# A change to a kernel

A Trainium2 kernel in raw Bass. Each change is traced through the code before it is run; then its result is given, and at the end why.

## The inputs

From the reference program:

~~~python
kernel_name = 'mk_adaln_ffn_d2_seqx_r4_35e4f6'
~~~

The reference program's inputs, by name, type and shape:

~~~text
x: float32 [8, 256, 1024]
itok_B_1_14: int32 [8]
itok_B_1_7: int32 [8]
L0_cond_weight: float32 [16, 1024, 1024]
L0_ffn_gamma: float32 [1024]
L0_ffn_beta: float32 [1024]
L0_ffn_w1: float32 [1024, 1024]
L0_ffn_b1: float32 [1024]
L0_ffn_w3: float32 [1024, 1024]
L0_ffn_b3: float32 [1024]
L1_cond_weight: float32 [1024, 1024]
L1_cond_bias: float32 [1024]
L1_cond_lora_a_weights: float32 [8, 16, 1024]
L1_cond_lora_b_weights: float32 [8, 1024, 16]
L1_cond_scaling_factors: float32 [8]
L1_ffn_W_res: float32 [16, 1024]
L1_ffn_W_pre: float32 [4, 1024]
L1_ffn_W_post: float32 [4, 1024]
L1_ffn_H_res_base: float32 [4, 4]
L1_ffn_H_pre_base: float32 [4]
L1_ffn_H_post_base: float32 [4]
L1_ffn_gate: float32 [1]
L1_ffn_W_branch: float32 [256, 256]
~~~

## The kernel

This version passes the check below. Parts that the changes do not touch are left out, as marked.

~~~python
from contextlib import ExitStack
import concourse.bass as bass
from concourse import mybir
F32 = mybir.dt.float32
F32R = mybir.dt.float32r
BF16 = mybir.dt.bfloat16
F16 = mybir.dt.float16
I32 = mybir.dt.int32
ALU = mybir.AluOpType
ACT = mybir.ActivationFunctionType
AX = mybir.AxisListType
P = 128
LN_EPS = 1e-5
RMS_EPS = 1.1920929e-07
# ... lines 15 to 19 left out
SINKHORN = 50
def adaln_ffn(nc, x_tok, x_tr, cond_w, ids_cond, ids_lora, gamma, beta, w1, b1, w3, b3, base_w, base_w_nat,
              lora_a, lora_bt, lora_b_nat, bias_row, bias_col, scaling, head_w, head_base, gate, branch_w, out):
    NB, _, NTOK, D = x_tok.shape
    KC = D // P
    PAIRS = KC // 2
    S = NTOK * P
    NT = NB * NTOK
    H2 = D // 2
    NA, RANK = lora_bt.shape[0], lora_bt.shape[1]
    NS = 4
    C = D // NS
    NH = head_w.shape[2]
    NR = NS * NS
    LO, LZ = 2 * 32, 3 * 32
    VC = 32
    GROUP = NT // 2
    HG = GROUP // 2
# ... lines 38 to 41 left out
    TQ = P // NS
    SEL_BANK = 4
    BLK = 5
    CHAINS = NT // HG
# ... lines 46 to 52 stand in the diff
    c_dram = nc.dram_tensor("lorahead_scratch", (NA, RANK, NH), F32).ap()
    low_dram = nc.dram_tensor("stack_low_scratch", (NB * RANK + 1, D + NH), F32).ap()
    cb_dram = nc.dram_tensor("biashead_scratch", (1, NH), F32).ap()
    def wait(eng, sem, n):
        if isinstance(n, int) and n <= 0:
            return
        eng.wait_ge(sem, n)
    with ExitStack() as ctx:
# ... lines 61 to 89 left out
        def sem(name):
            return ctx.enter_context(nc.semaphore(name))
        PS = ctx.enter_context(nc.psum_tensor("PS", [P, 8, H2], F32))
        T_BANK, O_BANK, LL_BANK, LG_BANK = 4, 6, 6, 7
# ... lines 94 to 128 left out
        zall = sb("zall", [P, NT, NH], F32)
        hbase = sb("hbase", [P, NH], F32)
        ids = sb("ids", [1, 2, NB], I32)
        gate_c = sb("gate_c", [P, 4], F32)
        round_c = sb("round_c", [P, 2], F32)
# ... lines 134 to 166 left out
        xp = [sb(f"xp{t}", [P, C], F32) for t in range(NTOK)]
        xpT_hi = sb("xpT_hi", [P, NTOK, 2, P], F32R)
        xpT_lo = sb("xpT_lo", [P, NTOK, 2, P], F32R)
        over_w1 = sb("over_w1", [P, 334], F32)
        sq = sb("sq", [P, D], F32)
        hd = sb("hd", [P, 8, NTOK], F32)
        sm = sb("sm", [P, NTOK, 2, NS], F32)
        smr = sb("smr", [P, 3, NTOK * 2], F32)
        hp = sb("hp", [P, NT, 2, NS], F32)
        kmat = [sb(f"kmat{i}", [P, HG, NS, NS], F32) for i in range(CHAINS)]
        kmat_t = [sb(f"kmat_t{i}", [P, HG, NS, NS], F32) for i in range(CHAINS)]
        kprod = [sb(f"kprod{i}", [P, HG, NS, NS], F32) for i in range(CHAINS)]
        ksum = [sb(f"ksum{i}", [P, HG, NS], F32) for i in range(CHAINS)]
        ka = [sb(f"ka{i}", [P, HG, NS], F32) for i in range(CHAINS)]
        kb = [sb(f"kb{i}", [P, HG, NS], F32) for i in range(CHAINS)]
# ... lines 182 to 184 left out
        hz = sb("hz", [P, NTOK, NH], F32)
# ... lines 186 to 188 left out
        mask_r = sb("mask_r", [P, NS], F32)
        hsr = sb("hsr", [P, 2, 2, GROUP * NS, NS], F32)
        mask = sb("mask", [P, TQ], F32)
        br = sb("br", [P, NB, NTOK * C], F32)
        post = [sb(f"post{i}", [P, P, NS], F32) for i in range(2)]
        blk = [sb(f"blk{i}", [P, NS, TQ, NS], F32) for i in range(BLK)]
        def last_blk(i):
            return my[i % MIX][:, :, P * (i // MIX):P * (i // MIX + 1)].rearrange("p j (t q) -> p j t q", q=NS)
        hs = [sb(f"hs{g}", [P, NS, GROUP, NS], F32) for g in range(2)]
# ... lines 198 to 222 left out
        xt_done, xh_done, xl_done = sem("xt_done"), sem("xh_done"), sem("xl_done")
        a_ld, a_hi, a_lo, e_ld, e_hi, all_ld = sem("a_ld"), sem("a_hi"), sem("a_lo"), sem("e_ld"), sem("e_hi"), sem("all_ld")
# ... lines 225 to 231 stand in the diff
        sk_step, sk_exp = [sem(f"sk_step{i}") for i in range(CHAINS)], sem("sk_exp")
        k_step = [sem(f"k_step{i}") for i in range(CHAINS)]
        my_ld = [sem(f"my_ld{i}") for i in range(MIX)]
        o_st = [sem(f"o_st{i}") for i in range(MIX)]
        sel_set, mask_set = sem("sel_set"), sem("mask_set")
        hs_mm, hs_step, post_done, blk_done = sem("hs_mm"), sem("hs_sb"), sem("post_done"), sem("blk_done")
        pm_done, pm_ev, nblk_done, fm_done = sem("pm_done"), sem("pm_ev"), sem("nblk_done"), sem("fm_done")
        nx_ld = [sem(f"nx_ld{i}") for i in range(LAST)]
# ... lines 240 to 246 stand in the diff
        NW = 2 * KC
        NST = 3 * KC
# ... lines 249 to 251 left out
        G_OPS = 3
        HD_OPS = 14
# ... lines 254 to 264 stand in the diff
        def _(sp):
            sp.dma_start(ids[0:1, 0, :], ids_cond).then_inc(ids_ld, 16)
# ... lines 267 to 273 left out
            def load_w_only(s, pr):
# ... lines 275 to 277 left out
                else:
                    wait(sp, l0_pair, (s - 1) * PAIRS + pr + 1)
# ... lines 280 to 386 left out
            def load_x1n(b, t):
                sp.wait_ge(x1_st[t], b * 16 + 16)
                wait(sp, xt_done, b * 4 + (2 * t - 2))
                sp.dma_start(x1n[t][:, :], x1_dram[bass.ds(NTOK * b + t, 1), :, :].rearrange("a p n -> (a p) n")
                             ).then_inc(x1n_ld[t], 16)
            def load_lora(b):
                a = sp.value_load(ids[0:1, 1, bass.ds(b, 1)], min_val=0, max_val=NA - 1)
                wait(sp, a_lo, b)
                sp.dma_start(a_st[:, :, :], lora_a[bass.ds(a, 1), :, :, :].rearrange("a p c r -> (a p) c r")).then_inc(a_ld, 16)
                wait(sp, e_hi, b)
                sp.dma_start(estage[32:32 + RANK, :], low_dram[RANK * b:RANK * (b + 1), :]).then_inc(e_ld, 16)
                for r in (0, 64):
                    sp.dma_start(estage[r:r + RANK, 0:D], lora_bt[bass.ds(a, 1), :, :].rearrange("a r n -> (a r) n")).then_inc(e_ld, 16)
                    sp.dma_start(estage[r:r + RANK, D:D + NH], c_dram[bass.ds(a, 1), :, :].rearrange("a r n -> (a r) n")).then_inc(e_ld, 16)
# ... lines 401 to 407 stand in the diff
                if not first:
                    store_y(b - 1)
                if not last:
                    for t in range(NTOK):
                        load_x1n(b + 1, t)
                    load_lora(b + 1)
# ... lines 414 to 479 left out
        def _(pool):
# ... lines 481 to 483 left out
            nc.gpsimd.affine_select(out=ident[:, :], in_=ident[:, :], compare_op=ALU.not_equal, fill=1.0,
                                    base=0, pattern=[[-1, P]], channel_multiplier=1).then_inc(id_set, 1)
# ... lines 486 to 509 left out
            def lora_lo(b):
                pool.wait_ge(a_hi, b + 1)
                nc.gpsimd.tensor_tensor(av_lo[:, :, 0:RANK], a_st[:, :, :], av_hi[:, :, 0:RANK],
                                        ALU.subtract).then_inc(a_lo, 1)
# ... lines 514 to 517 left out
            nc.gpsimd.memset(es[:, :].bitcast(F32), 0.0)
            nc.gpsimd.memset(ls[:, :].bitcast(F32), 0.0).then_inc(b_zero, 1)
# ... lines 520 to 527 stand in the diff
                act.wait_ge(wld[pr], pair_loads(GUEST - 1, pr) + 16)
                if pr == PAIRS - 1:
                    act.wait_ge(all_st, 64)
                nc.scalar.activation(w_hi[pr][:, :, :], w_raw[pr][:, :, :], ACT.Copy).then_inc(whi_done, 1)
            def evac_stage(m):
                wq = (w1q, w3q)[m // KC]
                act.wait_ge(st_T, m + 1)
                nc.scalar.activation(wq[:, :, (m % KC) * P:(m % KC + 1) * P],
                                     PS[:, stage_bank(m), :].bitcast(F16).rearrange("p (c n) -> p c n", c=KC),
                                     ACT.Identity, bias=round_c[:, 1:2]).then_inc(st_ev, 1)
            def evac_scales(w, v):
                act.wait_ge(sc_mm, w + 1)
                nc.scalar.activation(vecs[:, v, :].rearrange("p (b n) -> p b n", b=2), PS[:, O_BANK:O_BANK + 2, :],
                                     ACT.Copy).then_inc(sc_ev, 1)
# ... lines 542 to 546 left out
            def statistics(s, t):
# ... lines 548 to 552 left out
                nc.scalar.activation(ln_sq(s, t)[:, :], hbuf[t][:, :], ACT.Square, bias=lnst[:, t, 0:1],
                                     accum_out=lnst[:, t, 10:11]).then_inc(ln_stat, 1)
# ... lines 555 to 569 left out
            def evac_T(s, t, which):
                done, ev = (t1_done, e1_done) if which == 1 else (t3_done, e3_done)
# ... lines 572 to 648 left out
            def evac_xT(b, t):
                for h in range(2):
                    act.wait_ge(xt_done, 4 * b + 2 * t + h + 1)
                    wait(act, l1_done, 4 * (b - 1) + 2 * t + 2)
                    nc.scalar.activation(xT_hi[:, 4 * h:4 * h + 4, t * P:(t + 1) * P],
                                         PS[:, T_BANK + h, :].rearrange("p (c n) -> p c n", c=4), ACT.Copy).then_inc(xh_done, 1)
# ... lines 655 to 707 left out
            def lora_hi(b):
                act.wait_ge(a_ld, 16 * (b + 1))
                wait(act, ll_done, b)
                nc.scalar.activation(av_hi[:, :, 0:RANK], a_st[:, :, :], ACT.Copy).then_inc(a_hi, 1)
            def stack_hi(b):
                act.wait_ge(e_ld, 16 * 7 * (b + 1))
                wait(act, l1_done, 4 * b)
                wait(act, lg_done, b)
                nc.scalar.activation(es[0:LZ, :], estage[:, :], ACT.Copy, scale=e_scale[:, 0:1]).then_inc(e_hi, 1)
            def evac_ll(b):
                act.wait_ge(ll_done, b + 1)
                nc.scalar.activation(fbuf[:, :], PS[:, LL_BANK, 0:S], ACT.Copy)
                nc.scalar.activation(ls[0:RANK, :], PS[0:RANK, LL_BANK, 0:S], ACT.Copy)
                nc.scalar.activation(ls[32:32 + RANK, :], PS[0:RANK, LL_BANK, 0:S], ACT.Copy).then_inc(f_done, 1)
            def evac_y(b, t):
                for h in range(2):
# ... lines 724 to 737 stand in the diff
                nc.scalar.activation(br[:, b, :], PS[:, LL_BANK, 0:NTOK * C], ACT.Copy).then_inc(br_ev, 1)
            def selectors():
                for r in range(NS):
                    ins = nc.scalar.activation(sel[:, :, r], ident[:, :], ACT.Copy)
                ins.then_inc(sel_set, 1)
# ... lines 743 to 749 stand in the diff
            gelu(NB - 2, 1)
            quant1(NB - 1, 0)
# ... lines 752 to 758 left out
            quant2(NB - 1, 0)
            evac_T(NB - 1, 0, 3)
# ... lines 761 to 802 stand in the diff
                nc.scalar.activation(hr, hr, ACT.Exp).then_inc(sk_exp, 1)
            def post_block(n, tile):
                wait(act, pm_done, n - 1)
                for q in range(NS):
                    ins = nc.scalar.activation(post[n % 2][:, :, q], ident[:, :], ACT.Copy, scale=hp[:, tile, 1, q:q + 1])
                ins.then_inc(post_done, 1)
            def mix_block(k):
                act.wait_ge(mask_set, 1)
                act.wait_ge(hs_step, 2 * (k // HG + 1))
                if k >= BLK:
                    act.wait_ge(pm_done, unit(k - BLK) + 1)
                for j in range(NS):
                    for q in range(NS):
                        ins = nc.scalar.activation(blk[k % BLK][:, j, :, q], mask[:, :], ACT.Copy,
                                                   scale=hs[k // GROUP][:, j, k % GROUP, q:q + 1])
                ins.then_inc(blk_done, 1)
            step_b(0, first=True)
            act.wait_ge(gate_step, 1)
            nc.scalar.activation(gate_c[:, 2:3], gate_c[:, 1:2], ACT.Exp).then_inc(gate_exp, 1)
# ... lines 822 to 829 stand in the diff
                nc.scalar.activation(to[:, :, :].rearrange("p (b j) c -> p b (j c)", b=2), PS[:, b:b + 2, :],
# ... lines 831 to 837 stand in the diff
            evac_mix(1, mr[1])
            post_block(3, MIXED + 1)
            evac_xp(NB - 1)
# ... lines 841 to 868 left out
        def _(pe):
# ... lines 870 to 1042 left out
            def x_transposes(b, t):
                pe.wait_ge(x1n_ld[t], 16 * (b + 1))
                for h in range(2):
# ... lines 1046 to 1051 left out
                    for c in range(4):
                        tr = pe.transpose(PS[:, T_BANK + h, c * P:(c + 1) * P],
# ... lines 1054 to 1067 left out
            def base(b, t, h, part=range(KC)):
                if isinstance(b, int) and b == 0:
                    pe.wait_ge(l0_evac, NTOK * (NB - 1) + t + 1)
                else:
                    pe.wait_ge(y_ev, b * 4 + (2 * t + h - 3))
                pe.wait_ge(xl_done, 4 * b + 2 * t + 2)
                for c in part:
                    for xx, ws in ((xT_hi, w_hi), (xT_hi, w_lo), (xT_lo, w_hi)):
                        pe.matmul(PS[:, 2 * t + h, :], xx[:, c, t * P:(t + 1) * P],
                                  ws[c // 2][:, c % 2, h * H2:(h + 1) * H2],
                                  start=(c == 0 and xx is xT_hi and ws is w_hi), stop=False)
            def low_rank(b, t, h):
                pe.wait_ge(ls_done, b + 1)
                pe.wait_ge(e_hi, b + 1)
# ... lines 1082 to 1088 stand in the diff
                    mm = pe.matmul(PS[:, LG_BANK, t * NH:(t + 1) * NH], ls[:, t * P:(t + 1) * P], es[:, D:D + NH],
# ... lines 1090 to 1099 stand in the diff
                pe.wait_ge(wb_split, 2)
                pe.wait_ge(xpl_done, b + 1)
                for t in range(NTOK):
                    for c in range(2):
                        for xx, ws in ((xpT_hi, wb_hi), (xpT_hi, wb_lo), (xpT_lo, wb_hi)):
                            mm = pe.matmul(PS[:, LL_BANK, t * C:(t + 1) * C], xx[:, t, c, :], ws[:, c, :],
                                           start=(c == 0 and xx is xpT_hi and ws is wb_hi), stop=(c == 1 and xx is xpT_lo))
                mm.then_inc(br_done, 1)
            def select(c):
                pe.wait_ge(sel_set, 1)
                pe.wait_ge(sk_step[c], SK_OPS)
                if c < 2:
                    pe.wait_ge(xl_done, 4 * NB)
                elif c == 2:
                    pe.wait_ge(br_ev, NB)
                else:
                    pe.wait_ge(xpl_done, NB)
                w = HG * NR
                for j in range(NS):
                    mm = pe.matmul(PS[:, SEL_BANK + c, j * w:(j + 1) * w],
# ... lines 1120 to 1138 stand in the diff
                    x_transposes(b + 1, 0)
                base(b, 1, 1)
                low_rank(b, 1, 1)
                if not last:
                    x_transposes(b + 1, 1)
# ... lines 1144 to 1181 left out
            def rest_part(n, tile, xs, done):
                if n < 2:
                    pe.wait_ge(y_ev, 4 * NB)
# ... lines 1185 to 1192 left out
                for j in range(NS):
                    mm = pe.matmul(region(n, j), pt[:, j * P:(j + 1) * P],
                                   br[:, tile // NTOK, (tile % NTOK) * C:(tile % NTOK + 1) * C], start=False, stop=(done and j % 2 == 1))
# ... lines 1196 to 1205 stand in the diff
                mm.then_inc(pm_done, 1)
            def last(i):
# ... lines 1208 to 1214 stand in the diff
                else:
                    pe.wait_ge(f_add, i - 1)
                for j in range(NS):
                    mm = pe.matmul(region(i, j), last_blk(i)[:, j, :, :].rearrange("p t q -> p (t q)"), ny[i][:, j, :],
# ... lines 1219 to 1238 stand in the diff
            branch(NB - 1)
            mix(2)
            mix(3)
            select(1)
            for k in range(HG, GROUP):
# ... lines 1244 to 1255 stand in the diff
        def _(dve):
            nc.vector.memset(round_c[:, 0:1], ROUND)
            nc.vector.memset(round_c[:, 1:2], -HALF).then_inc(ones_set, 1)
# ... lines 1259 to 1262 left out
            def quantise_stage(m):
# ... lines 1264 to 1267 left out
                for u in (m, m + 1):
                    dve.wait_ge(st_max, 2 * m + 1 + u - m)
                    nc.vector.tensor_scalar(wsc[:, 1, u:u + 1], wsc[:, 0, u:u + 1], 1.0 / QMAX, Q_FLOOR,
                                            ALU.mult, ALU.max).then_inc(st_max, 1)
# ... lines 1272 to 1386 left out
            def lo_xT(b, t):
                for h in range(2):
                    dve.wait_ge(xh_done, 4 * b + 2 * t + h + 1)
                    nc.vector.tensor_tensor(xT_lo[:, 4 * h:4 * h + 4, t * P:(t + 1) * P],
                                            PS[:, T_BANK + h, :].rearrange("p (c n) -> p c n", c=4),
                                            xT_hi[:, 4 * h:4 * h + 4, t * P:(t + 1) * P], ALU.subtract).then_inc(xl_done, 1)
            def step_a(s):
# ... lines 1394 to 1408 left out
                if s == HEADS_3:
                    dve.wait_ge(all_high, 4)
                    nc.vector.scalar_tensor_tensor(out=heads_in[:, :], in0=heads_in[:, :], scalar=all_scale[:, 0:1],
                                                   in1=heads_hi[:, :], op0=ALU.mult, op1=ALU.subtract).then_inc(all_low, 1)
# ... lines 1413 to 1418 left out
                step_a(s)
            def lo_stacks(b):
# ... lines 1421 to 1436 stand in the diff
                link(nc.vector.tensor_tensor(hd[:, 4, :], hd[:, 4, :], hd[:, 1, :], ALU.mult))
                link(nc.vector.tensor_scalar(hd[:, 4, :], hd[:, 4, :], -0.5, 1.5, ALU.mult, ALU.add))
                link(nc.vector.tensor_tensor(hd[:, 5, :], hd[:, 4, :], hd[:, 3, :], ALU.mult))
                dve.wait_ge(lg_done, b + 1)
                for t in range(NTOK):
                    nc.vector.scalar_tensor_tensor(out=hz[:, t, :], in0=PS[:, LG_BANK, t * NH:(t + 1) * NH],
                                                   scalar=hd[:, 5, t:t + 1], in1=hbase[:, :],
# ... lines 1444 to 1481 stand in the diff
            lo_xT(0, 1)
            scale_w1(NB - 2, 1)
# ... lines 1484 to 1497 left out
            def rows(v, n):
                return v.rearrange("p t (i o) -> p t i o", o=1).to_broadcast([P, n, NS, NS])
            def cols(v, n):
                return v.rearrange("p t (o j) -> p t o j", o=1).to_broadcast([P, n, NS, NS])
            def sinkhorn_start(c, between):
                part = slice(c % 2 * HG, (c % 2 + 1) * HG)
                z = zall[:, c * HG:(c + 1) * HG, 0:NR].rearrange("p t (i j) -> p t i j", i=NS)
                hr, sz, s0, s1 = chain_res(c), skz[:, part], ska[:, 0, part], ska[:, 1, part]
# ... lines 1506 to 1521 left out
                sk_link(nc.vector.tensor_reduce(s0, hr.rearrange("p t i j -> p t j i"), AX.X, ALU.add), 7)
                sk_link(nc.vector.reciprocal(s1, s0), 8)
                nc.vector.tensor_tensor(kmat[c][:, :, :, :], hr, cols(s1, HG), ALU.mult).then_inc(k_step[c], 1)
                nc.vector.tensor_tensor(kmat_t[c][:, :, :, :].rearrange("p t j i -> p t i j"), hr, cols(s1, HG),
# ... lines 1526 to 1611 stand in the diff
            step_b(1)
            gate_rest()
# ... lines 1614 to 1638 stand in the diff
                dve.wait_ge(pm_done, unit(GROUP + i) + 1)
                nc.vector.tensor_tensor(last_blk(i)[:, :, :, :],
                                        mask[:, :].rearrange("p (a t o) -> p a t o", a=1, o=1).to_broadcast([P, NS, TQ, NS]),
                                        hs[1][:, :, LAST + i, :].rearrange("p j (o q) -> p j o q", o=1).to_broadcast([P, NS, TQ, NS]), ALU.mult).then_inc(nblk_done, 1)
            def last_add(i):
                if i == LAST - 1:
                    for h in range(2):
                        dve.wait_ge(fm_done, LAST + h)
                        nc.vector.tensor_tensor(nr[i][:, 2 * h:2 * h + 2, :].rearrange("p j c -> p (j c)"),
                                                PS[:, 2 * (i % 2) + h, :],
                                                nr[i][:, 2 * h:2 * h + 2, :].rearrange("p j c -> p (j c)"), ALU.add).then_inc(f_add, 1)
# ... lines 1650 to 1667 left out
    I = {k: np.asarray(v) for k, v in inputs.items()}
# ... lines 1669 to 1712 left out
~~~

## The check

Each version is built for the chip and then run in the instruction-level simulator with its race detector on. The run must end, and the outputs must be finite and agree with the reference within bounds. A version can fail by a data race, a semaphore race, a deadlock, NaN or inf, wrong values, a read of memory that it has not written, or a refusal by the build. The simulator fills memory that was never written with NaN and refuses most reads of bytes that still belong to an earlier tile. The race detector takes semaphore waits and drains, with what follows from them, as order. Queue order serves between TensorE's matmuls and transposes, except in the row-tile case below; on another engine it does not order a compute instruction's write after an earlier compute instruction's read, whatever the distance. It also counts as data races, when nothing orders them, two engines on one PSUM bank and 32-partition quadrant, reads included; two matmuls from different row tiles of one tiling mode into one bank and quadrant; and two Pool instructions in which different Q7 cores both read or both write the same 16 partitions, the cores being counted from each operand's start partition. A wait on an engine's compute instruction covers its earlier compute instructions. Most reads of SBUF or PSUM bytes last written under another tensor's name are refused, padding included.

## Change 1, to the kernel above

~~~diff
--- before.py
+++ after.py
@@ -46,7 +46,7 @@
     LAST = HG
     MIXED = NT - LAST
     BY_ACT = (LAST - 1,)
-    BY_DVE = (1, 8, 9, 10, 11)
+    BY_POOL = (1, 8, 9, 10, 11)
     AHEAD = 2
     x1_dram = nc.dram_tensor("x1_scratch", (NT, P, D), F32).ap()
     y_dram = nc.dram_tensor("y_scratch", (NT, P, D), F32).ap()
@@ -225,7 +225,8 @@
         all_high, all_low, all_st = sem("all_high"), sem("all_low"), sem("all_st")
         ll_done, f_done, ls_done = sem("ll_done"), sem("f_done"), sem("ls_done")
         l1_done, lg_done, y_ev, ss_done = sem("l1_done"), sem("lg_done"), sem("y_ev"), sem("ss_done")
-        hd_step, hd_sqrt, hd_exp, xp_step = sem("hd_step"), sem("hd_sqrt"), sem("hd_exp"), sem("xp_step")
+        hd_step, hd_sqrt, hd_exp = sem("hd_step"), sem("hd_sqrt"), sem("hd_exp")
+        xp_at = [sem(f"xp_at{t}") for t in range(NTOK)]
         xpT_done, xph_done, xpl_done, br_done = sem("xpT_done"), sem("xph_done"), sem("xpl_done"), sem("br_done")
         br_ev = sem("br_ev")
         y_st = [sem(f"y_st{t}") for t in range(NTOK)]
@@ -240,7 +241,7 @@
         ny_ld = [sem(f"ny_ld{i}") for i in range(LAST)]
         f_add, ablk_done = sem("f_add"), sem("ablk_done")
         n_st = sem("n_st")
-        b_zero = sem("b_zero")
+        b_zero, pblk_done = sem("b_zero"), sem("pblk_done")
         gate_step, gate_exp = sem("gate_step"), sem("gate_exp")
         block = ctx.enter_context(nc.Block())
         B_LOADS = 6
@@ -254,11 +255,13 @@
         K_OPS = 6
         SK_OPS = 11
         STARTS = {2: 0, 4: 1, 6: 2}
-        SHARES = {2: (3, 3, 3, 3), 3: (3, 3, 2, 4), 4: (2, 3, 3, 3), 5: (3, 3, 3, 3), 7: (3, 3, 4, 0)}
-        FIRST_REST, SECOND_SHARES = 2, (4, 4)
+        SHARES = {2: (2, 3, 3, 3), 3: (3, 3, 3, 4), 4: (2, 3, 3, 4), 5: (3, 3, 3, 3), 7: (4, 3, 3, 0)}
+        FIRST_REST, SECOND_SHARES = (2, 0), (0, 2, 4, 4)
         WARM_ITERS, WARM_LAST = 3, 40
         def unit(k):
             return k if k < 2 else k + 2 if k < GROUP else k + LAST
+        def xp_bank(b):
+            return T_BANK + 1 if b == NB - 2 else LG_BANK
         def chain_res(c):
             return hres[c // 2][:, c % 2 * HG:(c % 2 + 1) * HG]
         @block.sync
@@ -401,7 +404,7 @@
                     sp.dma_start(e_scale[r:r + RANK, :], scaling[bass.ds(a, 1), :].to_broadcast([RANK, 1])).then_inc(e_ld, 16)
             def store_y(b):
                 for t in range(NTOK):
-                    sp.wait_ge(xp_step, 8 * b + 7 + t)
+                    sp.wait_ge(xp_at[t], NS * (b + 1))
                     sp.dma_start(y_dram[bass.ds(NTOK * b + t, 1), :, :].rearrange("a p n -> (a p) n"), y[t][:, :]
                                  ).then_inc(y_st[t], 16)
             def step_b(b, first=False, last=False):
@@ -520,8 +523,35 @@
             pool.wait_ge(b_zero, 1)
             nc.gpsimd.memset(ls[0:32, :].bitcast(F32), 1.0)
             nc.gpsimd.memset(ls[32:64, :].bitcast(F32), 1.0).then_inc(b_set, 1)
-            for b in range(NB):
-                lora_lo(b)
+            def gather(b, tiles):
+                pool.wait_ge(hd_step, HD_OPS * (b + 1) + (b == NB - 1))
+                wait(pool, xpT_done, b)
+                prod = sq[:, :].rearrange("p (r c) -> p r c", r=NS)
+                for t in tiles:
+                    nc.gpsimd.tensor_tensor(prod, y[t][:, :].rearrange("p (r c) -> p r c", r=NS),
+                                            hp[:, NTOK * b + t, 0, :].rearrange("p (r o) -> p r o", o=1).to_broadcast([P, NS, C]),
+                                            ALU.mult).then_inc(xp_at[t], 1)
+                    pool.wait_ge(xp_at[t], NS * b + 1)
+                    nc.gpsimd.tensor_tensor(sq[:, 0:H2], sq[:, 0:H2], sq[:, H2:D], ALU.add).then_inc(xp_at[t], 1)
+                    pool.wait_ge(xp_at[t], NS * b + 2)
+                    nc.gpsimd.tensor_tensor(xp[t][:, :], sq[:, 0:C], sq[:, C:H2], ALU.add).then_inc(xp_at[t], NS - 2)
+                    pool.wait_ge(xp_at[t], NS * (b + 1))
+            def mix_block(k):
+                pool.wait_ge(mask_set, 1)
+                pool.wait_ge(hs_step, 2 * (k // HG + 1))
+                if k >= BLK:
+                    pool.wait_ge(pm_done, unit(k - BLK) + 1)
+                nc.gpsimd.tensor_tensor(blk[k % BLK][:, :, :, :],
+                                        mask[:, :].rearrange("p (a t o) -> p a t o", a=1, o=1).to_broadcast([P, NS, TQ, NS]),
+                                        hs[k // GROUP][:, :, k % GROUP, :].rearrange("p j (o q) -> p j o q", o=1).to_broadcast([P, NS, TQ, NS]),
+                                        ALU.mult).then_inc(pblk_done, 1)
+            lora_lo(0)
+            for b in range(NB - 1):
+                lora_lo(b + 1)
+                gather(b, (1,))
+            gather(NB - 1, range(NTOK))
+            for k in BY_POOL:
+                mix_block(k)
         @block.scalar
         def _(act):
             def split_hi(pr):
@@ -724,14 +754,25 @@
                     act.wait_ge(l1_done, 4 * b + 2 * t + h + 1)
                     wait(act, y_st[t], 16 * b)
                     nc.scalar.activation(y[t][:, h * H2:(h + 1) * H2], PS[:, 2 * t + h, :], ACT.Copy).then_inc(y_ev, 1)
+            def square_half(b, t, h):
+                act.wait_ge(l1_done, 4 * b + 2 * t + h + 1)
+                act.wait_ge(ss_done, NTOK * b + t * (h + 1))
+                act.wait_ge(xp_at[1], NS * b)
+                nc.scalar.activation(sq[:, h * H2:(h + 1) * H2], PS[:, 2 * t + h, :], ACT.Square,
+                                     accum_out=hd[:, 7 * h, t:t + 1]).then_inc(ss_done, 1)
+            def evac_y_half(b, t, h):
+                act.wait_ge(l1_done, 4 * b + 2 * t + h + 1)
+                act.wait_ge(y_st[t], 16 * b)
+                nc.scalar.activation(y[t][:, h * H2:(h + 1) * H2], PS[:, 2 * t + h, :], ACT.Copy).then_inc(y_ev, 1)
             def square(b, t):
                 act.wait_ge(y_ev, 4 * b + 2 * t + 2)
+                wait(act, xp_at[1], NS * b)
                 nc.scalar.activation(sq[:, :], y[t][:, :], ACT.Square, accum_out=hd[:, 0, t:t + 1]).then_inc(ss_done, 1)
             def head_root(b):
-                act.wait_ge(hd_step, HD_OPS * b + 1)
+                act.wait_ge(hd_step, HD_OPS * b + (2 if b == NB - 1 else 1))
                 nc.scalar.activation(hd[:, 2, :], hd[:, 1, :], ACT.Sqrt).then_inc(hd_sqrt, 1)
             def head_exp(b):
-                act.wait_ge(hd_step, HD_OPS * b + 11)
+                act.wait_ge(hd_step, HD_OPS * b + (12 if b == NB - 1 else 11))
                 nc.scalar.activation(hp[:, NTOK * b:NTOK * (b + 1), :, :], sm[:, :, :, :], ACT.Exp).then_inc(hd_exp, 1)
             def evac_branch(b):
                 act.wait_ge(br_done, b + 1)
@@ -743,7 +784,7 @@
             def evac_xp(b):
                 act.wait_ge(xpT_done, b + 1)
                 wait(act, br_done, b)
-                nc.scalar.activation(xpT_hi[:, :, :, :], PS[:, LG_BANK, :].rearrange("p (t c n) -> p t c n", t=NTOK, c=2),
+                nc.scalar.activation(xpT_hi[:, :, :, :], PS[:, xp_bank(b), :].rearrange("p (t c n) -> p t c n", t=NTOK, c=2),
                                      ACT.Copy).then_inc(xph_done, 1)
             ln_root(NB - 1, 0)
             evac_T(NB - 2, 0, 3)
@@ -761,42 +802,52 @@
             gelu(NB - 1, 1)
             quant2(NB - 1, 1)
             evac_T(NB - 1, 1, 3)
-            def step_b(b, first=False, last=False):
+            def step_b(b, first=False):
                 stack_hi(b)
                 evac_ll(b)
-                if not first:
-                    evac_xp(b - 1)
                 if b in STARTS:
                     exponentials(STARTS[b])
                 if first:
                     evac_xT(1, 0)
+                else:
+                    evac_xp(b - 1)
                 evac_y(b, 0)
                 square(b, 0)
+                lora_hi(b + 1)
                 if not first:
                     evac_branch(b - 1)
-                if last:
-                    mix_block(0)
-                    post_block(0, 0)
-                    post_block(1, 1)
-                if not last:
-                    lora_hi(b + 1)
-                    if not first:
-                        evac_xT(b + 1, 0)
+                    evac_xT(b + 1, 0)
                 nc.scalar.activation(hd[:, 6, 0:1], round_c[:, 0:1], ACT.Sqrt)
                 evac_y(b, 1)
-                if not last:
-                    evac_xT(b + 1, 1)
+                evac_xT(b + 1, 1)
                 square(b, 1)
                 head_root(b)
                 head_exp(b)
+            def step_last(b):
+                stack_hi(b)
+                evac_ll(b)
+                for h in range(2):
+                    square_half(b, 0, h)
+                    evac_y_half(b, 0, h)
+                post_block(0, 0)
+                post_block(1, 1)
+                nc.scalar.activation(hd[:, 6, 0:1], round_c[:, 0:1], ACT.Sqrt)
+                square_half(b, 1, 0)
+                evac_y_half(b, 1, 0)
+                square_half(b, 1, 1)
+                head_root(b)
+                evac_y_half(b, 1, 1)
+                evac_xp(b - 1)
             act.wait_ge(b_ld, 16 * B_LOADS)
             nc.scalar.activation(wb_hi[:, :, :], wbst[:, :, :], ACT.Copy).then_inc(wb_split, 1)
             lora_hi(0)
-            def exponentials(c):
+            def exponentials(c, between=None):
                 part = slice(c % 2 * HG, (c % 2 + 1) * HG)
                 hr = chain_res(c)
                 act.wait_ge(sk_step[c], 2)
                 nc.scalar.activation(hr, skz[:, part], ACT.Exp, scale=INV_TAU).then_inc(sk_exp, 1)
+                if between:
+                    between(NB - 1)
                 act.wait_ge(sk_step[c], 3)
                 nc.scalar.activation(ska[:, 1, part], ska[:, 0, part], ACT.Ln).then_inc(sk_exp, 1)
                 act.wait_ge(sk_step[c], 6)
@@ -822,8 +873,10 @@
             selectors()
             for b in range(1, NB - 1):
                 step_b(b)
-            step_b(NB - 1, last=True)
-            exponentials(3)
+            step_last(NB - 1)
+            exponentials(3, head_exp)
+            mix_block(0)
+            evac_branch(NB - 2)
             def evac_mix(n, to):
                 act.wait_ge(pm_done, n + 1)
                 b = 2 * (n % 2)
@@ -831,7 +884,7 @@
                                      ACT.Copy).then_inc(pm_ev, 1)
             def mixed(k):
                 post_block(unit(k), k)
-                if k not in BY_DVE:
+                if k not in BY_POOL:
                     mix_block(k)
             evac_mix(0, mr[0])
             post_block(2, MIXED)
@@ -1082,7 +1135,7 @@
                 pe.matmul(PS[:, 2 * t + h, :], ls[:, t * P:(t + 1) * P], es[:, h * H2:(h + 1) * H2],
                           start=False, stop=True).then_inc(l1_done, 1)
             def heads(b):
-                wait(pe, xpl_done, b)
+                wait(pe, xpl_done, min(b, NB - 2))
                 for t in range(NTOK):
                     pe.matmul(PS[:, LG_BANK, t * NH:(t + 1) * NH], fbuf[:, t * P:(t + 1) * P], ident[:, VC:VC + NH],
                               start=True, stop=False)
@@ -1090,10 +1143,12 @@
                                    start=False, stop=True)
                 mm.then_inc(lg_done, 1)
             def branch_transposes(b):
+                if b == NB - 2:
+                    pe.wait_ge(xl_done, 4 * NB)
                 for t in range(NTOK):
-                    pe.wait_ge(xp_step, 8 * b + 7 + t)
+                    pe.wait_ge(xp_at[t], NS * (b + 1))
                     for c in range(2):
-                        tr = pe.transpose(PS[:, LG_BANK, (2 * t + c) * P:(2 * t + c + 1) * P], xp[t][:, c * P:(c + 1) * P],
+                        tr = pe.transpose(PS[:, xp_bank(b), (2 * t + c) * P:(2 * t + c + 1) * P], xp[t][:, c * P:(c + 1) * P],
                                           ident[:, :])
                 tr.then_inc(xpT_done, 1)
             def branch(b):
@@ -1120,19 +1175,17 @@
                                    sel[:, j * TQ:(j + 1) * TQ, :].rearrange("p t q -> p (t q)"),
                                    chain_res(c).rearrange("p t q r -> p (t q r)"), start=True, stop=True)
                 mm.then_inc(hs_mm, 1)
-            def step_b(b, first=False, last=False):
+            def step_b(b, last=False):
                 base(b, 0, 0)
                 low_and_heads(b)
-                if last:
-                    select(0)
-                if not first:
+                base(b, 0, 1)
+                if not last:
                     branch_transposes(b - 1)
-                base(b, 0, 1)
                 low_rank(b, 0, 0)
                 low_rank(b, 0, 1)
-                if not first:
+                base(b, 1, 0)
+                if not last:
                     branch(b - 1)
-                base(b, 1, 0)
                 low_rank(b, 1, 0)
                 heads(b)
                 if not last:
@@ -1196,10 +1249,10 @@
                 if done:
                     mm.then_inc(pm_done, 1)
             def mix_part(n, k):
-                if k in BY_DVE:
-                    pe.wait_ge(nblk_done, BY_DVE.index(k) + 1)
+                if k in BY_POOL:
+                    pe.wait_ge(pblk_done, BY_POOL.index(k) + 1)
                 else:
-                    pe.wait_ge(blk_done, k + 1 - sum(a < k for a in BY_DVE))
+                    pe.wait_ge(blk_done, k + 1 - sum(a < k for a in BY_POOL))
                 for j in range(NS):
                     mm = pe.matmul(region(n, j), blk[k % BLK][:, j, :, :].rearrange("p t q -> p (t q)"), my[k % MIX][:, j, :],
                                    start=False, stop=(j % 2 == 1))
@@ -1208,7 +1261,7 @@
                 if i in BY_ACT:
                     pe.wait_ge(ablk_done, BY_ACT.index(i) + 1)
                 else:
-                    pe.wait_ge(nblk_done, len(BY_DVE) + i + 1 - sum(a < i for a in BY_ACT))
+                    pe.wait_ge(nblk_done, i + 1 - sum(a < i for a in BY_ACT))
                 pe.wait_ge(ny_ld[i], 16)
                 if i < 2:
                     pe.wait_ge(pm_ev, NT - 1 + i)
@@ -1219,20 +1272,27 @@
                                    start=True, stop=True)
                     if j == NS - 1 or (i == LAST - 1 and j == 1):
                         mm.then_inc(fm_done, 1)
-            def keep_warm():
-                pe.wait_ge(hs_step, 4)
-                pe.wait_ge(k_step[2], 3 + K_OPS * (SINKHORN - 1 - WARM_ITERS))
+            def keep_warm(c):
+                pe.wait_ge(hs_step, 2 * c)
+                pe.wait_ge(k_step[c], 3 + K_OPS * (SINKHORN - 1 - WARM_ITERS))
                 for i in range(WARM_LAST):
                     pe.transpose(PS[:, SEL_BANK + i // 4 % 2, (i % 4) * P:(i % 4 + 1) * P], ident[:, :], ident[:, :])
-            def mix(k):
+            def mix_rest(k):
                 pe.wait_ge(my_ld[k % MIX], 32 * (k // MIX + 1))
                 rest_part(unit(k), k, mr[k % MIX], False)
+            def mix(k):
+                mix_rest(k)
                 mix_part(unit(k), k)
             def rest_only(n, i):
                 pe.wait_ge(nx_ld[i], 16)
                 rest_part(n, MIXED + i, nr[i], True)
-            mix(0)
-            mix(1)
+            branch_transposes(NB - 2)
+            select(0)
+            for k in range(2):
+                mix_rest(k)
+            branch(NB - 2)
+            for k in range(2):
+                mix_part(unit(k), k)
             rest_only(2, 0)
             branch_transposes(NB - 1)
             rest_only(3, 1)
@@ -1244,12 +1304,16 @@
                 mix(k)
             rest_only(10, 2)
             rest_only(11, 3)
-            keep_warm()
+            keep_warm(2)
             select(2)
-            for k in range(GROUP, MIXED - 1):
+            for k in range(GROUP, GROUP + 2):
+                mix_rest(k)
+            for k in range(GROUP, GROUP + 2):
+                mix_part(unit(k), k)
+            for k in range(GROUP + 2, MIXED):
                 mix(k)
+            keep_warm(3)
             select(3)
-            mix(MIXED - 1)
             for i in range(LAST):
                 last(i)
         @block.vector
@@ -1421,16 +1485,24 @@
                 dve.wait_ge(f_done, b + 1)
                 nc.vector.tensor_tensor(ls[LO:LO + RANK, :], PS[0:RANK, LL_BANK, 0:S], ls[0:RANK, :],
                                         ALU.subtract).then_inc(ls_done, 1)
-            def softmaxes(b):
+            def logits(b):
                 k = HD_OPS * b
                 n = [0]
                 def link(ins):
                     n[0] += 1
                     ins.then_inc(hd_step, 1)
                     dve.wait_ge(hd_step, k + n[0])
-                dve.wait_ge(ss_done, NTOK * (b + 1))
-                nc.vector.tensor_scalar(hd[:, 1, :], hd[:, 0, :], 1.0 / D, RMS_EPS, ALU.mult, ALU.add).then_inc(hd_step, 1)
-                n[0] += 1
+                if b < NB - 1:
+                    dve.wait_ge(ss_done, NTOK * (b + 1))
+                    nc.vector.tensor_scalar(hd[:, 1, :], hd[:, 0, :], 1.0 / D, RMS_EPS, ALU.mult, ALU.add).then_inc(hd_step, 1)
+                    n[0] += 1
+                else:
+                    dve.wait_ge(ss_done, NTOK * b + 3)
+                    link(nc.vector.tensor_scalar(hd[:, 1, :], hd[:, 0, :], 1.0 / D, RMS_EPS, ALU.mult, ALU.add))
+                    dve.wait_ge(ss_done, NTOK * b + 4)
+                    nc.vector.scalar_tensor_tensor(out=hd[:, 1, :], in0=hd[:, 7, :], scalar=1.0 / D, in1=hd[:, 1, :],
+                                                   op0=ALU.mult, op1=ALU.add).then_inc(hd_step, 1)
+                    n[0] += 1
                 dve.wait_ge(hd_sqrt, b + 1)
                 link(nc.vector.reciprocal(hd[:, 3, :], hd[:, 2, :]))
                 link(nc.vector.tensor_tensor(hd[:, 4, :], hd[:, 3, :], hd[:, 3, :], ALU.mult))
@@ -1444,38 +1516,38 @@
                                                    op0=ALU.mult, op1=ALU.add).then_inc(hd_step, 1)
                 n[0] += 2
                 dve.wait_ge(hd_step, k + n[0])
-                hl = hz[:, :, NR:NH].rearrange("p t (k i) -> p t k i", k=2)
                 nc.vector.tensor_copy(zall[:, NTOK * b:NTOK * (b + 1), :], hz[:, :, :]).then_inc(hd_step, 1)
                 n[0] += 1
+                return n, link
+            def part_maxima(b, n, link):
+                hl = hz[:, :, NR:NH].rearrange("p t (k i) -> p t k i", k=2)
                 link(nc.vector.tensor_reduce(smr[:, 0, :].rearrange("p (t k) -> p t k", t=NTOK), hl, AX.X, ALU.max))
                 nc.vector.tensor_tensor(sm[:, :, :, :], hl, smr[:, 0, :].rearrange("p (t k i) -> p t k i", t=NTOK, i=1)
                                         .to_broadcast([P, NTOK, 2, NS]), ALU.subtract).then_inc(hd_step, 1)
                 n[0] += 1
-                assert n[0] == 11
+            def part_sums(b, n, link):
                 dve.wait_ge(hd_exp, b + 1)
                 hb = hp[:, NTOK * b:NTOK * (b + 1), :, :]
                 link(nc.vector.tensor_reduce(smr[:, 1, :].rearrange("p (t k) -> p t k", t=NTOK), hb, AX.X, ALU.add))
                 link(nc.vector.reciprocal(smr[:, 2, :], smr[:, 1, :]))
                 link(nc.vector.tensor_tensor(hb, hb, smr[:, 2, :].rearrange("p (t k i) -> p t k i", t=NTOK, i=1)
                                              .to_broadcast([P, NTOK, 2, NS]), ALU.mult))
-                assert n[0] == HD_OPS
-            def gather_first(b):
+                assert n[0] == HD_OPS + (b == NB - 1)
+            def softmaxes(b):
+                n, link = logits(b)
+                part_maxima(b, n, link)
+                part_sums(b, n, link)
+            def gather(b):
                 wait(dve, xpT_done, b)
-                for t in range(NTOK):
-                    nc.vector.tensor_scalar(xp[t][:, :], y[t][:, 0:C], hp[:, NTOK * b + t, 0, 0:1], None, ALU.mult).then_inc(xp_step, 1)
-            def gather_next(b, r):
-                for t in range(NTOK):
-                    dve.wait_ge(xp_step, 8 * b + 2 * r + t - 1)
-                    nc.vector.scalar_tensor_tensor(out=xp[t][:, :], in0=y[t][:, r * C:(r + 1) * C],
-                                                   scalar=hp[:, NTOK * b + t, 0, r:r + 1], in1=xp[t][:, :],
-                                                   op0=ALU.mult, op1=ALU.add).then_inc(xp_step, 1)
-            def gather(b):
-                gather_first(b)
+                nc.vector.tensor_scalar(xp[0][:, :], y[0][:, 0:C], hp[:, NTOK * b, 0, 0:1], None, ALU.mult).then_inc(xp_at[0], 1)
                 for r in range(1, NS):
-                    gather_next(b, r)
+                    dve.wait_ge(xp_at[0], NS * b + r)
+                    nc.vector.scalar_tensor_tensor(out=xp[0][:, :], in0=y[0][:, r * C:(r + 1) * C],
+                                                   scalar=hp[:, NTOK * b, 0, r:r + 1], in1=xp[0][:, :],
+                                                   op0=ALU.mult, op1=ALU.add).then_inc(xp_at[0], 1)
             def lo_xp(b):
                 dve.wait_ge(xph_done, b + 1)
-                nc.vector.tensor_tensor(xpT_lo[:, :, :, :], PS[:, LG_BANK, :].rearrange("p (t c n) -> p t c n", t=NTOK, c=2),
+                nc.vector.tensor_tensor(xpT_lo[:, :, :, :], PS[:, xp_bank(b), :].rearrange("p (t c n) -> p t c n", t=NTOK, c=2),
                                         xpT_hi[:, :, :, :], ALU.subtract).then_inc(xpl_done, 1)
             lo_xT(0, 0)
             centre(NB - 1, 0)
@@ -1526,86 +1598,91 @@
                                         ALU.mult).then_inc(k_step[c], 1)
                 nc.vector.memset(kb[c][:, :, :], 1.0).then_inc(k_step[c], 1)
             done = [0] * CHAINS
-            def half(chains, row):
+            def half(chains, row, beside=None):
                 mat, vec, new = (kmat, kb, ka) if row else (kmat_t, ka, kb)
                 at = [3 + K_OPS * done[c] + (0 if row else 3) for c in chains]
                 for c, k in zip(chains, at):
                     dve.wait_ge(k_step[c], k)
                     nc.vector.tensor_tensor(kprod[c][:, :, :, :], mat[c][:, :, :, :], cols(vec[c][:, :, :], HG),
                                             ALU.mult).then_inc(k_step[c], 1)
+                if beside:
+                    beside(0 if row else 2)
                 for c, k in zip(chains, at):
                     dve.wait_ge(k_step[c], k + 1)
                     nc.vector.tensor_reduce(ksum[c][:, :, :], kprod[c][:, :, :, :], AX.X, ALU.add).then_inc(k_step[c], 1)
+                if beside:
+                    beside(1 if row else 3)
                 for c, k in zip(chains, at):
                     dve.wait_ge(k_step[c], k + 2)
                     nc.vector.reciprocal(new[c][:, :, :], ksum[c][:, :, :]).then_inc(k_step[c], 1)
-            def iterations(n, *chains):
+            def iterations(n, *chains, beside=None):
                 for _ in range(n):
-                    half(chains, True)
-                    half(chains, False)
+                    half(chains, True, beside)
+                    half(chains, False, beside)
                     for c in chains:
                         done[c] += 1
+            def finish_part(c, i):
+                hr = chain_res(c)
+                if i == 0:
+                    assert done[c] == SINKHORN - 1
+                    dve.wait_ge(k_step[c], 3 + K_OPS * (SINKHORN - 1))
+                    nc.vector.tensor_tensor(hr.rearrange("p t i j -> p t j i"), kprod[c][:, :, :, :], rows(kb[c][:, :, :], HG),
+                                            ALU.mult).then_inc(sk_step[c], 1)
+                elif i == 1:
+                    dve.wait_ge(sk_step[c], 9)
+                    nc.vector.tensor_scalar(hr, hr, gate_c[:, 2:3], None, ALU.mult).then_inc(sk_step[c], 1)
+                elif i == 2:
+                    dve.wait_ge(sk_step[c], 10)
+                    diag = hr.rearrange("p t i j -> p t (i j)")[:, :, 0:NR:NS + 1]
+                    nc.vector.tensor_scalar(diag, diag, gate_c[:, 3:4], None, ALU.add).then_inc(sk_step[c], 1)
             def sinkhorn_finish(c):
-                assert done[c] == SINKHORN - 1
-                hr = chain_res(c)
-                dve.wait_ge(k_step[c], 3 + K_OPS * (SINKHORN - 1))
-                nc.vector.tensor_tensor(hr.rearrange("p t i j -> p t j i"), kprod[c][:, :, :, :], rows(kb[c][:, :, :], HG),
-                                        ALU.mult).then_inc(sk_step[c], 1)
-                dve.wait_ge(sk_step[c], 9)
-                nc.vector.tensor_scalar(hr, hr, gate_c[:, 2:3], None, ALU.mult).then_inc(sk_step[c], 1)
-                dve.wait_ge(sk_step[c], 10)
-                diag = hr.rearrange("p t i j -> p t (i j)")[:, :, 0:NR:NS + 1]
-                nc.vector.tensor_scalar(diag, diag, gate_c[:, 3:4], None, ALU.add).then_inc(sk_step[c], 1)
+                for i in range(3):
+                    finish_part(c, i)
             def nothing(i):
                 pass
             def step_b(b, first=False, last=False):
                 def share(i):
                     if b in SHARES:
                         iterations(SHARES[b][i], *((0,) if b < 4 else (0, 1) if b < 6 else (1, 2)))
-                    elif b == NB - 2 and i == 0:
-                        iterations(FIRST_REST, 0, 1)
-                        sinkhorn_finish(0)
-                    elif b == NB - 2 and i >= 2:
-                        iterations(SECOND_SHARES[i - 2], 1, 2)
+                    elif b == NB - 2:
+                        if i < 2 and FIRST_REST[i]:
+                            iterations(FIRST_REST[i], 0, 1)
+                            if done[0] == SINKHORN - 1:
+                                sinkhorn_finish(0)
+                        iterations(SECOND_SHARES[i], 1, 2)
                 lo_stacks(b)
-                if not first:
-                    lo_xp(b - 1)
                 if b in STARTS:
                     sinkhorn_start(STARTS[b], nothing)
-                if last:
-                    pick(0)
-                    mix_block(1)
                 share(0)
+                if not first and not last:
+                    lo_xp(b - 1)
                 share(1)
                 if not last:
                     lo_xT(b + 1, 0)
                 share(2)
-                if not last:
-                    lo_xT(b + 1, 1)
+                if last:
+                    return
+                lo_xT(b + 1, 1)
                 softmaxes(b)
-                if not last:
-                    gather(b)
+                gather(b)
                 share(3)
+            def pick_part(c, i):
+                own = hsr[:, 0, :, :, :].rearrange("p j m r -> p (j m) r")
+                m = NS * HG * NS
+                if i == 0:
+                    dve.wait_ge(mask_set, 2)
+                    dve.wait_ge(hs_mm, c + 1)
+                    wait(dve, hs_step, 2 * c)
+                    nc.vector.tensor_tensor(own, PS[:, SEL_BANK + c, 0:m * NS].rearrange("p (m r) -> p m r", r=NS),
+                                            mask_r[:, :].rearrange("p (m r) -> p m r", m=1).to_broadcast([P, m, NS]),
+                                            ALU.mult).then_inc(hs_step, 1)
+                elif i == 1:
+                    dve.wait_ge(hs_step, 2 * c + 1)
+                    nc.vector.tensor_reduce(hs[c // 2][:, :, c % 2 * HG:(c % 2 + 1) * HG, :],
+                                            own.rearrange("p (j t q) r -> p j t q r", j=NS, q=NS), AX.X, ALU.add).then_inc(hs_step, 1)
             def pick(c):
-                dve.wait_ge(mask_set, 2)
-                dve.wait_ge(hs_mm, c + 1)
-                wait(dve, hs_step, 2 * c)
-                m = NS * HG * NS
-                own = hsr[:, 0, :, :, :].rearrange("p j m r -> p (j m) r")
-                nc.vector.tensor_tensor(own, PS[:, SEL_BANK + c, 0:m * NS].rearrange("p (m r) -> p m r", r=NS),
-                                        mask_r[:, :].rearrange("p (m r) -> p m r", m=1).to_broadcast([P, m, NS]),
-                                        ALU.mult).then_inc(hs_step, 1)
-                dve.wait_ge(hs_step, 2 * c + 1)
-                nc.vector.tensor_reduce(hs[c // 2][:, :, c % 2 * HG:(c % 2 + 1) * HG, :],
-                                        own.rearrange("p (j t q) r -> p j t q r", j=NS, q=NS), AX.X, ALU.add).then_inc(hs_step, 1)
-            def mix_block(k):
-                dve.wait_ge(hs_step, 2 * (k // HG + 1))
-                if k >= BLK:
-                    dve.wait_ge(pm_done, unit(k - BLK) + 1)
-                nc.vector.tensor_tensor(blk[k % BLK][:, :, :, :],
-                                        mask[:, :].rearrange("p (a t o) -> p a t o", a=1, o=1).to_broadcast([P, NS, TQ, NS]),
-                                        hs[k // GROUP][:, :, k % GROUP, :].rearrange("p j (o q) -> p j o q", o=1).to_broadcast([P, NS, TQ, NS]),
-                                        ALU.mult).then_inc(nblk_done, 1)
+                for i in range(2):
+                    pick_part(c, i)
             step_b(0, first=True)
             nc.vector.tensor_reduce(mask[:, :], ident[:, :].rearrange("p (t q) -> p t q", q=NS), AX.X, ALU.max).then_inc(mask_set, 1)
             nc.vector.tensor_reduce(mask_r[:, :], ident[:, :].rearrange("p (t q) -> p q t", q=NS), AX.X, ALU.max).then_inc(mask_set, 1)
@@ -1614,25 +1691,25 @@
             for b in range(2, NB - 1):
                 step_b(b)
             step_b(NB - 1, last=True)
+            head_n, head_link = logits(NB - 1)
             def beside_last_start(i):
                 if i == 0:
-                    gather_first(NB - 1)
+                    part_maxima(NB - 1, head_n, head_link)
+                elif i == 1:
+                    part_sums(NB - 1, head_n, head_link)
                 else:
-                    gather_next(NB - 1, i)
+                    pick(0)
             sinkhorn_start(3, beside_last_start)
-            gather_next(NB - 1, 3)
-            iterations(4, 1, 3)
+            lo_xp(NB - 2)
+            iterations(SINKHORN - 1 - done[1], 1, 3)
+            iterations(1, 3, beside=lambda i: finish_part(1, i))
             lo_xp(NB - 1)
-            iterations(SINKHORN - 1 - done[1], 1, 3)
-            sinkhorn_finish(1)
-            iterations(6, 2, 3)
-            pick(1)
+            iterations(3, 2, 3)
+            iterations(1, 3, beside=lambda i: pick_part(1, i))
             iterations(SINKHORN - 1 - done[2], 2, 3)
-            sinkhorn_finish(2)
+            iterations(1, 3, beside=lambda i: finish_part(2, i))
             iterations(1, 3)
-            pick(2)
-            for k in BY_DVE[1:]:
-                mix_block(k)
+            iterations(1, 3, beside=lambda i: pick_part(2, i))
             iterations(SINKHORN - 1 - done[3], 3)
             sinkhorn_finish(3)
             def last_block(i):
~~~

### Trace

1. Hunks in order.
- `BY_DVE` becomes `BY_POOL`; blocks 1, 8, 9, 10, 11 go to Pool.
- `xp_step` becomes `xp_at[t]`; `pblk_done` is new.
- `SHARES`, `FIRST_REST` and `SECOND_SHARES` get new values; `xp_bank(b)` gives bank 5 for b = NB-2, else 7.
- `store_y` waits on `xp_at[t]`.
- Pool gets `gather` (scratch `sq`, output `xp[t]`) and `mix_block`.
- ACT gets `square_half`, `evac_y_half` and `step_last`; `head_exp(NB-1)` moves into `exponentials(3, ...)`, and `evac_branch(NB-2)` follows it.
- PE: `branch_transposes(NB-2)`, `select(0)` and `branch(NB-2)` move after the last step; `mix` is split, and `keep_warm(c)` is called twice.
- DVE: `softmaxes` is split in three; `gather` handles tile 0 only; `half` takes `beside`; `share` for NB-2 gains a condition on `done[0]`; the tail is reordered.

2. Sizes. The keys of `SHARES`, the `NB - 2` branch (missing key 6) and key 7 for the last step give NB = 8. With NTOK = 2: NT = 16, GROUP = 8, HG = 4, CHAINS = 4, LAST = 4, MIXED = 12, NS = 4.

3. `xp_at`. On DVE for tile 0, one increment plus three makes 4 per b. On Pool, 1 + 1 + (NS-2) = 4. Waits at `NS * b + 1`, `NS * b + 2` and `NS * (b + 1)` match. The Trainium skill says compute semaphores go by 1, while a Pool instruction here adds 2; the skill does not show a refusal of 2, so a small doubt stays. Can two engines meet one wait on `xp_at[0]`? Pool adds to it only for b = 7, after `hd_step >= 14*8+1`, which DVE reaches after its own gather(6). Closed.

4. `sq`. Pool gather(b) starts after `hd_step` 14*(b+1), hence after `ss_done`; ACT rewrites `sq` only after `xp_at[1] >= NS * b`. In `square_half` the `ss_done` waits are 14, 14, 15, 16 for (t,h) = (0,0), (0,1), (1,0), (1,1). Half 0 of tile 1 needs the first increment (15), half 1 the second (16). Closed. `hd` has 8 rows, so row 7 exists, and it is written before the DVE read at `ss_done` 18.

5. `hd_step` for b = 7. The two-part sum adds one: head_root waits +2, head_exp +12, and the last assert expects 15. Counting: 2 for the sums, reciprocal 3, the refinement ops, then `zall`, maxima and subtract at 12. This is the old 11 plus one, and Pool's `+ (b == NB - 1)` agrees.

6. `zall`. `logits(7)` ends with the `tensor_copy` into `zall` and no wait, then `sinkhorn_start(3, ...)` reads `z`. Is there a wait in between? Formerly the later `link` calls supplied it. The first lines of `sinkhorn_start` are left out, so a DVE read after write without a wait is possible but cannot be shown.

7. Banks. `branch_transposes(6)` writes bank 5 after `xl_done >= 32`, so `lo_xT` has finished with it. `select(1)` writes bank 5 after `branch(6)` on PE, which waits `xpl_done >= 7`, the DVE read that itself follows ACT's `xph_done`. `heads(7)` writes bank 7 after `xpl_done >= 6`, the last read of transposes(5). `branch_transposes(7)` writes bank 7 behind `xp_at >= 32`, after the logits were read. Closed.

8. Sinkhorn counts, chain 0. Every iteration adds 1 to `done[0]`, and the finish must meet `SINKHORN - 1` = 49. Old values: b=2 3+3+3+3 = 12; b=3 3+3+2+4 = 12, giving 24; b=4 2+3+3+3 = 11, giving 35; b=5 12, giving 47; then `FIRST_REST` 2 gives 49. That agrees with the assert of the passing code.

9. New values for chain 0. b=2: 2+3+3+3 = 11. b=3: 3+3+3+4 = 13, giving 24. b=4: 2+3+3+4 = 12, giving 36. b=5: 12, giving 48. All four `share` calls run for these steps, since the early `return` is only for `last`. At b=6, i=0, `FIRST_REST[0]` = 2 runs `iterations(2, 0, 1)`, so `done[0]` is 50.

10. Does anything still finish chain 0? The line is `if done[0] == SINKHORN - 1: sinkhorn_finish(0)`. 50 is not 49. At i=1 `FIRST_REST[1]` is 0, so the test is not evaluated again. The tail calls `finish_part(1, i)`, `finish_part(2, i)` and `sinkhorn_finish(3)`, never chain 0. The assert `done[c] == SINKHORN - 1` lives inside `finish_part` and is never reached for c = 0, so the build does not stop there.

11. Consequence. `sk_step[0]` gets its start increments, ending at 8 (`sk_link(..., 8)`). The finish would add three, as its waits at 9 and 10 and `SK_OPS = 11` show. PE's `select(0)` has `pe.wait_ge(sk_step[c], SK_OPS)`, which needs 11. PE stops there; `hs_mm` stays 0, so DVE's `pick(0)` waits at `dve.wait_ge(hs_mm, c + 1)` inside `sinkhorn_start(3)`. Pool and ACT then wait in `mix_block` on `hs_step`. Could the extra iteration's own waits fail first? Its `k_step[0]` thresholds are built from `done`, so they are met.

12. Chain 1: 12+12 = 24 after b=5, then 2+0+2+4+4 = 36, and b=7 adds 4+3+3 = 46. The tail runs 3 to reach 49, so `finish_part(1, 0)` passes its assert. Chain 2: 10+10 = 20, then 3, then the rest to 49. Chain 3 is filled up by `SINKHORN - 1 - done[3]`. Only chain 0 is off.

13. Last-block counts. `last(i)` now waits `nblk_done` from i+1, and DVE no longer adds mix blocks there; `pblk_done` indices 1 to 5 follow the order of `BY_POOL`. In `step_last` ACT reaches `evac_xp(6)` before DVE needs `xph_done` 7. These close. PE's `step_b` loses `first`; its calls are left out, so whether one passes it cannot be judged.

14. Weighing. The certain fault on every schedule is chain 0's missing finish: 50 iterations against an equality with 49, leaving `sk_step[0]` below 11 while `select(0)` waits. The `zall` read is a possible race that unseen lines would decide, and the increment of 2 is a lesser doubt. The forecast is a hang at `select(0)`.

Verdict before the run: it deadlocks (chance of passing: 3 in 100).

### Result

The version failed with a data race.

~~~text
RaceCondition: Single-core race (core 0)
READ(zall) without proper synchronization with prior op WRITE(zall) which is DVE instruction #1324, but this READ is only synchronized with DVE instructions through #1323.
Prior Instruction I-8950 : DVE TensorCopy wait:S[hd_step]>=107 out=[dt.float32@zall_set+336:[[384, 128], [1, 48]]] in=[dt.float32@hz_set:[[48, 128], [1, 48]]]  update:S[hd_step]++1
Current Instruction I-8951 : DVE TensorReduce out=[dt.float32@ska_set+16:[[64, 128], [1, 16]]] in=[dt.float32@zall_set+288:[[384, 128], [24, 4], [4, 4], [1, 4]]] op=AluOpType.max axis=AxisListType.X  update:S[sk_step3]++1
~~~

## Trying a fix

Step 6 names this race: `tensor_copy` into `zall`, waiting at 107, makes the tenth increment of `logits(7)`, and the reduce never waits for 108. `link` must supply that wait. Steps 8 to 11 expose the other fault, cured by lowering `FIRST_REST[0]` so chain 0 reaches 49.

~~~diff
--- before.py
+++ after.py
@@ -257,5 +257,5 @@
         STARTS = {2: 0, 4: 1, 6: 2}
         SHARES = {2: (2, 3, 3, 3), 3: (3, 3, 3, 4), 4: (2, 3, 3, 4), 5: (3, 3, 3, 3), 7: (4, 3, 3, 0)}
-        FIRST_REST, SECOND_SHARES = (2, 0), (0, 2, 4, 4)
+        FIRST_REST, SECOND_SHARES = (1, 0), (0, 2, 4, 4)
         WARM_ITERS, WARM_LAST = 3, 40
         def unit(k):
@@ -1517,6 +1517,5 @@
                 n[0] += 2
                 dve.wait_ge(hd_step, k + n[0])
-                nc.vector.tensor_copy(zall[:, NTOK * b:NTOK * (b + 1), :], hz[:, :, :]).then_inc(hd_step, 1)
-                n[0] += 1
+                link(nc.vector.tensor_copy(zall[:, NTOK * b:NTOK * (b + 1), :], hz[:, :, :]))
                 return n, link
             def part_maxima(b, n, link):
~~~

The wait at 108 puts the copy before the reduce and leaves the totals 12 and 15 unchanged. Chain 0 ends at 48 + 1 = 49 and is finished, so `select(0)` gets its 11. Chain 1 enters the tail at 45 and is filled from `done`. The remaining risk is a further race or circular wait in the reordered tail, which the early stop hid and left-out lines would decide; passing looks likelier than not. Chance of passing: 77 in 100.

The patched version passed the check.

With both hunks the version passes, so the race is gone and chain 0 is finished. No run tested either hunk alone or showed the hang, and the patched version was not run on a chip. The patch cures both faults. `link` also adds a wait after the copy in every earlier step, ahead of `part_maxima`. Chain 0 runs one iteration fewer beside chain 1.

## Why change 1 failed

Vector queue order does not make a read that directly follows a write safe: a wait has to reach the write's increment or that of a later compute instruction of the same engine, directly or through another engine's wait, or a drain has to stand between them. The check takes waits and drains as order and says that queue order serves between TensorE's matmuls and transposes, except in the row-tile case; its message finds the reduce synchronized only through #1323, one instruction short of the copy. The Trainium skill's Vector page says that DRAIN does not make a same-engine read after write safe. A chip may be exposed as well: the reduce reads tiles 12 and 13 before the copied tiles 14 and 15, and no run here shows whether the copy has landed by then. Before the change the later `link` waits in `softmaxes` covered the copy.

The trace in hindsight. Step 6 reached the very pair but left it open, as a read that "is possible but cannot be shown", and step 14 ranked it below the hang. It allowed for a wait inside `sinkhorn_start`. The printed code argued against that: the old caller arrived through `softmaxes`, whose `link` waits already covered `zall`, so no `hd_step` wait was needed there. The two steps also never compared when each fault is met. DVE passes the `zall` read before `pick(0)`, the place where the missing `hs_mm` would stop it, so the race comes first even if PE is stuck.

The arithmetic of steps 8 to 11 holds, but no run shows that hang.

To carry over. When a helper that ended in self-waits is split, and its last write now stands directly before a reader on the same queue of an engine other than TensorE, check that a wait before the reader covers that write, directly or through another engine's wait, by its own increment or that of a later compute instruction, or that a drain does. When two faults are found, compare how far each engine gets before ranking them.
